# A change to a kernel

A Trainium2 kernel in raw Bass. Each change is traced through the code before it is run; then its result is given, and at the end why.

## The inputs

From the reference program:

~~~python
kernel_name = 'mk_cond_resid_d1_seqx_r2_8d1098'
_drawn_inputs = setup_inputs
def setup_inputs(seed: int=0):
    np.random.seed(seed)
    _w = jnp.asarray
    def _rec_inputs():
        import jax
        import jax.numpy as jnp
        _rk = jax.random.key(seed)
        x = -0.0003929 + 0.9999 * jax.random.normal(jax.random.fold_in(_rk, 1), (64, 128, 2048), jnp.float32)
        _lenS = 128 - jax.random.randint(jax.random.fold_in(_rk, 7), (64,), 0, max(1, 128 // 4) + 1, jnp.int32)
        _lenS2 = 128 - jax.random.randint(jax.random.fold_in(_rk, 8), (64,), 0, max(1, 128 // 4) + 1, jnp.int32)
        itok_B_8_3872 = jax.random.randint(jax.random.fold_in(_rk, 11), (64,), 8, 3873, jnp.int32)
        return (x, itok_B_8_3872)
    x, itok_B_8_3872 = _rec_inputs()
    def _L0_cond_setup():
        import math
        import jax, jax.numpy as jnp
        import numpy as np
        H, N, B, L = (128, 64, 16, 2048)
        DT_MIN, DT_MAX = (0.001, 0.1)
        def _get_kernel(log_dt, C, log_A_real, A_imag, length):
            Cc = C[..., 0] + 1j * C[..., 1]
            dt = jnp.exp(log_dt)
            A = -jnp.exp(log_A_real) + 1j * A_imag
            dtA = A * dt[:, None]
            P = dtA[:, :, None] * jnp.arange(length, dtype=jnp.float32)
            Cs = Cc * (jnp.exp(dtA) - 1.0) / A
            K = 2.0 * jnp.einsum('hn,hnl->hl', Cs, jnp.exp(P)).real
            return K
        key = jax.random.key(seed)
        ks = jax.random.split(key, 6)
        u = jax.random.normal(ks[0], (B, H, L), dtype=jnp.float32)
        length = jax.random.randint(ks[1], (B,), 0, L)
        log_dt = jax.random.uniform(ks[2], (H,), dtype=jnp.float32) * (math.log(DT_MAX) - math.log(DT_MIN)) + math.log(DT_MIN)
        C = jax.random.normal(ks[3], (H, N, 2), dtype=jnp.float32)
        log_A_real = jnp.log(0.5 * jnp.ones((H, N), dtype=jnp.float32))
        A_imag = math.pi * jnp.broadcast_to(jnp.arange(N, dtype=jnp.float32), (H, N))
        D = jax.random.normal(ks[4], (H,), dtype=jnp.float32)
        return {'u': u, 'length': length, 'log_dt': log_dt, 'C': C, 'log_A_real': log_A_real, 'A_imag': A_imag, 'D': D}
    _L0_cond_all = _L0_cond_setup()
    _L0_cond_in = {k: v for k, v in _L0_cond_all.items() if k in ('log_dt', 'C', 'log_A_real', 'A_imag', 'D')}
    del _L0_cond_all
    return {'x': x, 'itok_B_8_3872': itok_B_8_3872, 'L0_cond_log_dt': _L0_cond_in['log_dt'], 'L0_cond_C': _L0_cond_in['C'], 'L0_cond_log_A_real': _L0_cond_in['log_A_real'], 'L0_cond_A_imag': _L0_cond_in['A_imag'], 'L0_cond_D': _L0_cond_in['D']}
def setup_inputs(seed=0):
    import zlib
    import numpy as np
    out = dict(_drawn_inputs(seed))
    spreads = {'L0_cond_log_A_real': (-0.6931471824645996, 0.2)}
    factors = {}
    for name, (base, spread) in spreads.items():
        noise = np.random.default_rng([zlib.crc32(name.encode()), seed]).standard_normal(out[name].shape)
        drawn = base * np.exp(spread * noise) if base else spread * noise
        out[name] = jnp.asarray(drawn.astype(out[name].dtype))
    for name, factor in factors.items():
        out[name] = (out[name] * factor).astype(out[name].dtype)
    return out
~~~

## The kernel

This version passes the check below. Parts that the changes do not touch are left out, as marked.

~~~python
import math
from contextlib import ExitStack
import concourse.bass as bass
from concourse import mybir
ALU = mybir.AluOpType
ACT = mybir.ActivationFunctionType
F32 = mybir.dt.float32
F32R = mybir.dt.float32r
I32 = mybir.dt.int32
B, H, L, N = 64, 128, 2048, 64
P = 128
BLK = 128
CHUNK = 2 * BLK
HALF = L // 2
CPH = HALF // CHUNK
NC = 2 * CPH
SQ = 16
SLOTS = 6
GROUPS = H // SLOTS
KROW = 384
PAD = BLK - 1
POWERS = [2 ** k for k in range(11)]
NPOW = len(POWERS)
# ... lines 24 to 43 stand in the diff
        def sb(name, shape, dt=F32):
            return ctx.enter_context(nc.sbuf_tensor(name, shape, dt))
        def sem(name):
            return ctx.enter_context(nc.semaphore(name))
        krows = nc.dram_tensor("krows", [H, KROW], F32)
# ... lines 49 to 51 left out
        dall = sb("dall", [P, H])
        dsel = sb("dsel", [P, 1])
        ilen = sb("ilen", [P, 1], I32)
        flen = sb("flen", [P, 1])
        ex0 = sb("ex0", [P, 1 + N])
        wide = sb("wide", [P, 3 * NPOW * N])
# ... lines 58 to 78 stand in the diff
        xall = sb("xall", [P, SLOTS, HALF])
        xs = [xall[:, i, :] for i in range(SLOTS)]
        room = sb("room", [P, 8, NC * B])
# ... lines 82 to 92 left out
        pf = [sb("pf0", [P, 2, CHUNK]), room[:, 7].rearrange("p (a q) -> p a q", a=2)]
        fhi = [sb(f"fhi{i}", [P, CHUNK], F32R) for i in range(2)]
        flo = [sb(f"flo{i}", [P, CHUNK], F32R) for i in range(2)]
        traw = [sb(f"traw{i}", [P, CHUNK]) for i in range(2)]
        thi = [sb(f"thi{i}", [P, CHUNK], F32R) for i in range(2)]
        tlo = [sb(f"tlo{i}", [P, CHUNK], F32R) for i in range(2)]
        npn = NPOW * N
        def view(t, a=0):
            return t[:, a:a + npn].rearrange("p (k n) -> p k n", n=N)
# ... lines 102 to 110 stand in the diff
            return ctx.enter_context(nc.psum_tensor(name, [P, 512], F32))
        xt = [bank("xt_even"), bank("xt_odd")]
# ... lines 113 to 118 stand in the diff
        s_prm = sem("s_prm")
        s_ca = sem("s_ca")
        s_len = sem("s_len")
        s_pool0 = sem("s_pool0")
# ... lines 123 to 127 left out
        s_lam = sem("s_lam")
        s_ex0 = sem("s_ex0")
# ... lines 130 to 151 stand in the diff
        s_tr = sem("s_tr")
        s_et = sem("s_et")
# ... lines 154 to 168 left out
        s_ulo = sem("s_ulo")
# ... lines 170 to 173 left out
        s_elo = sem("s_elo")
        s_eod = sem("s_eod")
        s_fhi = sem("s_fhi")
        s_flo = sem("s_flo")
        s_thi = sem("s_thi")
        s_tlo = sem("s_tlo")
        s_pred = sem("s_pred")
        s_pf = sem("s_pf")
        x_v = x.rearrange("b h (m f t) -> h f b m t", f=2, t=CHUNK)
        o_v = out.rearrange("b h (m f t) -> h f b m t", f=2, t=CHUNK)
        def groups(eng, body):
            for j in range(SLOTS):
                body(0, j)
            with eng.Fori(1, GROUPS - 1) as g:
                for j in range(SLOTS):
                    body(g, j)
            for h in range((GROUPS - 1) * SLOTS, H):
                body(h // SLOTS, h % SLOTS)
# ... lines 192 to 195 left out
        def chan(g, j):
            return g * SLOTS + j
        def chunks(t):
# ... lines 199 to 232 stand in the diff
            sp.dma_start(prm[:, 0:1], log_dt.rearrange("(h a) -> h a", a=1)).then_inc(s_prm, 16)
            sp.dma_start(prm[:, 1:1 + N], log_A_real).then_inc(s_prm, 16)
            sp.dma_start(cin[:], C.rearrange("h n c -> h (n c)")).then_inc(s_ca, 16)
            sp.dma_start(aim[:], A_imag).then_inc(s_ca, 16)
            sp.dma_start(dall[:], D.rearrange("(a h) -> a h", a=1).broadcast_to([P, H])).then_inc(s_len, 16)
            for f in range(2):
                sp.dma_start(ilen[f * B:(f + 1) * B, :], length.rearrange("(b a) -> b a", a=1)).then_inc(s_len, 16)
# ... lines 240 to 243 left out
            def store(g, j, m=slice(0, CPH)):
                for f in range(2):
                    sp.dma_start(o_v[chan(g, j), f, :, m],
                                 xs[j][f * B:(f + 1) * B, :].rearrange("p (m t) -> p m t", t=CHUNK)[:, m]
                                 ).then_inc(s_out[j], 16)
# ... lines 249 to 269 stand in the diff
                if exists(g, j, 2):
                    sp.wait_ge(s_intra, h + 1)
                    load_t(*on(g, j, 2))
# ... lines 273 to 279 stand in the diff
                sp.wait_ge(s_pred, 2 * H - 1 + part)
                store(*last, slice(part * CPH // 2, (part + 1) * CPH // 2))
            for j in range(SLOTS):
                sp.wait_ge(s_out[j], 32 * len(range(j, H, SLOTS)) + (32 if j == last[1] else 0))
        @block.gpsimd
        def _(pool):
            done = [0]
            def link(ins):
                done[0] += 1
                ins.then_inc(s_gp, 1)
                pool.wait_ge(s_gp, done[0])
            link(pool.memset(zpad[:], 0.0))
            link(pool.memset(ident[:], 0.0))
            link(pool.affine_select(out=ident[:], in_=ident[:], compare_op=ALU.not_equal, fill=1.0, base=0,
# ... lines 294 to 299 stand in the diff
            c_re = cin[:].rearrange("p (n c) -> p c n", c=2)[:, 0, :]
# ... lines 301 to 307 stand in the diff
            link(pool.tensor_tensor(t3, c_im, ar, ALU.mult))
            link(pool.tensor_tensor(g_im, c_re, ai, ALU.mult))
            link(pool.tensor_tensor(g_im, g_im, t3, ALU.add))
            pool.wait_ge(s_norm, 2)
            pool.tensor_tensor(g_re, g_re, norm, ALU.mult).then_inc(s_g, 1)
            pool.tensor_tensor(g_im, g_im, norm, ALU.mult).then_inc(s_g, 1)
# ... lines 314 to 338 stand in the diff
                    pool.wait_ge(s_y, 2 * chan(g, j) - 2)
                pool.tensor_tensor(flo[j % 2][:], pf[j % 2][:, 1, ::-1], fhi[j % 2][:].bitcast(F32),
                                   ALU.subtract).then_inc(s_flo, 1)
            def t_low(g, j):
                pool.wait_ge(s_thi, chan(g, j) + 1)
                pool.tensor_tensor(tlo[j % 2][:], traw[j % 2][:, ::-1], thi[j % 2][:].bitcast(F32),
# ... lines 345 to 355 stand in the diff
                if exists(g, j, -2):
# ... lines 357 to 368 stand in the diff
        @block.scalar
        def _(act):
            def copy(dst, src):
                return act.activation(dst, src, ACT.Copy)
            def x_high(g, j):
                act.wait_ge(s_tr, 2 * chan(g, j) + 1)
                copy(uhi[j % 3][:], xt[0][:]).then_inc(s_uhi, 1)
            def x_odd(g, j):
                act.wait_ge(s_tr, 2 * chan(g, j) + 2)
                copy(uod[j % 3][:], xt[1][:]).then_inc(s_uod, 1)
            act.wait_ge(s_arg, 1)
            for k in range(1, len(POWERS[::2])):
                act.activation(arg[:, k, :], arg[:, 0, :], ACT.Copy, scale=float(POWERS[2 * k])).then_inc(s_arg, 1)
# ... lines 382 to 385 left out
            act.activation(sn.rearrange("p k n -> p (k n)"), flat, ACT.Sin)
            act.activation(sh.rearrange("p k n -> p (k n)"), flat, ACT.Sin, scale=0.5).then_inc(s_sin, 1)
# ... lines 388 to 407 stand in the diff
            def e_odd(g, j):
                copy(eod[j % 2][:], e_bank(j)[:, P:2 * P]).then_inc(s_eod, 1)
            def f_high(g, j):
                act.wait_ge(s_pf, chan(g, j) + 1)
                if exists(g, j, -2):
                    act.wait_ge(s_y, 2 * chan(g, j) - 2)
                copy(fhi[j % 2][:], pf[j % 2][:, 1, ::-1]).then_inc(s_fhi, 1)
            def t_high(g, j):
                act.wait_ge(s_t[j % 2], 16 * (chan(g, 0) // 2 + j // 2 + 1))
                copy(thi[j % 2][:], traw[j % 2][:, ::-1]).then_inc(s_thi, 1)
# ... lines 418 to 429 left out
            def z_high(g, j):
                act.wait_ge(s_states, chan(g, j) + 1)
                copy(zhi[j % 2][:, B:], vb[j % 2][:, B:NC * B]).then_inc(s_zhi, 1)
            def slot(g, j):
                here, one, two = (g, j), on(g, j, 1), on(g, j, 2)
                has0, has1, has2 = exists(g, j, 0), exists(g, j, 1), exists(g, j, 2)
                if has0:
                    turn_evens(*here)
                if has1:
# ... lines 439 to 444 stand in the diff
                if has2:
# ... lines 446 to 456 stand in the diff
            groups(act, slot)
        @block.vector
        def _(dve):
            done = [0]
            def link(ins):
                done[0] += 1
                ins.then_inc(s_dve, 1)
                dve.wait_ge(s_dve, done[0])
            def less(dst, src, high):
                return dve.tensor_tensor(dst, src, high.bitcast(F32), ALU.subtract)
            def x_low(g, j):
                dve.wait_ge(s_uhi, chan(g, j) + 1)
                less(ulo[j % 3][:], xt[0][:], uhi[j % 3][:]).then_inc(s_ulo, 1)
# ... lines 470 to 490 left out
            def combine(lo, hi):
                m, s, f, re, im, t = (v[:, lo:hi, :] for v in (mag, sh, sn, lre, lim, view(q1)))
                link(dve.scalar_tensor_tensor(out=t, in0=s, scalar=-2.0, in1=s, op0=ALU.mult, op1=ALU.mult))
                dve.tensor_tensor(im, m, f, ALU.mult)
                link(dve.tensor_tensor(t, m, t, ALU.mult))
                dve.tensor_tensor(re, m, t, ALU.add).then_inc(s_lam, 1)
# ... lines 497 to 521 left out
            def take_turns(ins):
                done[0] += 1
                ins.then_inc(s_dve, 1)
                dve.wait_ge(s_dve, done[0] - 1)
            n = len(POWERS[::2]) * N
            k, r, q, src = whole[:, 0:n], q2[:, 0:n], q3[:, 0:n], arg[:, 0:len(POWERS[::2]), :].rearrange("p k n -> p (k n)")
            for step in range(5):
                take_turns(reduced_angle(step))
                if step == 0:
                    dve.wait_ge(s_arg, len(POWERS[::2]))
# ... lines 532 to 548 stand in the diff
            l1i = lim[:, 0, :]
            dve.wait_ge(s_g, 2)
            dve.tensor_tensor(t1, l1i, g_im, ALU.mult)
            dve.tensor_tensor(t3, l1i, g_re, ALU.mult)
# ... lines 553 to 601 stand in the diff
            def choose(g, j, part):
                a = part * 512
                dve.memset(tick[:, part:part + 1], 0.0)
                dve.copy_predicated(xs[j][:, a:a + 512], mask[:, a:a + 512], yb[j % 2][part][:]).then_inc(s_pred, 1)
# ... lines 606 to 633 left out
            def slot(g, j):
                h = chan(g, j)
                here, one, two, back = (g, j), on(g, j, 1), on(g, j, 2), on(g, j, -1)
                has0, has1, has2, hasb = exists(g, j, 0), exists(g, j, 1), exists(g, j, 2), exists(g, j, -1)
# ... lines 638 to 644 left out
                if has1:
                    pairs(*one)
                if has0:
                    z_low(*here)
# ... lines 649 to 659 stand in the diff
                dve.wait_ge(s_y, 2 * H - 1 + part)
                choose((H - 1) // SLOTS, (H - 1) % SLOTS, part)
        @block.tensor
        def _(pe):
            pe.wait_ge(s_pool0, 1)
            def keep_warm(n, bank):
                for _ in range(n):
                    pe.transpose(bank[:, 0:P], ident[:], ident[:])
            def turn_x(g, j, par):
# ... lines 669 to 671 left out
                for c in range(CPH):
                    b = 2 * c + par
                    mm = pe.transpose(xt[par][:, c * P:(c + 1) * P], xs[j][:, b * BLK:(b + 1) * BLK], ident[:])
# ... lines 675 to 701 left out
            def toep_even(g, j, c):
                k, b = j % 2, slice(c * P, (c + 1) * P)
                if c == 0:
                    if exists(g, j, -1):
                        pe.wait_ge(s_tlo, chan(g, j))
                    else:
                        pe.wait_ge(s_tlo0, 1)
                    if exists(g, j, -2):
                        pe.wait_ge(s_pred, 2 * chan(g, j) - 2)
                three(y_cols(g, j, c), uhi[j % 3][:, b], ulo[j % 3][:, b], thi[k][:], tlo[k][:], c % 2 == 0, False)
            def toep_odd(g, j, c):
                k, b = j % 2, slice(c * P, (c + 1) * P)
                mm = pe.matmul(y_cols(g, j, c)[:, BLK:2 * BLK], uod[j % 3][:, b], traw[k][:, :BLK - 1:-1], start=False,
                               stop=False, skip_group_check=True)
                if c == CPH - 1:
                    mm.then_inc(s_intra, 1)
            def from_state(g, j, c):
# ... lines 719 to 722 left out
                mm = three(y_cols(g, j, c), zhi[k][:, b], zlo[k][:, b], fhi[k][:], flo[k][:], False, c % 2 == 1)
                if c % 2:
                    mm.then_inc(s_y, 1)
            def slot(g, j):
                here, one, two = (g, j), on(g, j, 1), on(g, j, 2)
                has0, has1, has2 = exists(g, j, 0), exists(g, j, 1), exists(g, j, 2)
                if has1:
                    chunk_sums(*one)
# ... lines 731 to 804 stand in the diff
_INS = ['x', 'itok_B_8_3872', 'L0_cond_log_dt', 'L0_cond_C', 'L0_cond_log_A_real', 'L0_cond_A_imag', 'L0_cond_D']
def kernel(**inputs):
# ... lines 807 to 820 left out
~~~

## The check

Each version is built for the chip and then run in the instruction-level simulator with its race detector on. The run must end, and the outputs must be finite and agree with the reference within bounds. A version can fail by a data race, a semaphore race, a deadlock, NaN or inf, wrong values, a read of memory that it has not written, or a refusal by the build. The simulator fills memory that was never written with NaN and refuses most reads of bytes that still belong to an earlier tile. The race detector takes semaphore waits and drains, with what follows from them, as order. Queue order serves between TensorE's matmuls and transposes, except in the row-tile case below; on another engine it does not order a compute instruction's write after an earlier compute instruction's read, whatever the distance. It also counts as data races, when nothing orders them, two engines on one PSUM bank and 32-partition quadrant, reads included; two matmuls from different row tiles of one tiling mode into one bank and quadrant; and two Pool instructions in which different Q7 cores both read or both write the same 16 partitions, the cores being counted from each operand's start partition. A wait on an engine's compute instruction covers its earlier compute instructions. Most reads of SBUF or PSUM bytes last written under another tensor's name are refused, padding included.

## Change 1, to the kernel above

~~~diff
--- before.py
+++ after.py
@@ -24,20 +24,20 @@
 R_POW = POWERS.index(CHUNK)
 A_POW = POWERS.index(SQ)
 EVERY = (NC - 1) * B
-XSPLIT = 40
 BANKS = 5
-STEPS = [("bsel", 8), ("bsel", 12), ("Yk", 8), ("Yk", 12), ("Y2", 8), ("Y2", 12), ("Y1", 8), ("Y1", 12),
-         ("Yk", 0), ("Yk", 4), ("bsel", 0), ("bsel", 4), ("Y1", 0), ("Y1", 4), ("Y2", 0), ("Y2", 4),
-         ("K", 0), ("K", 4), ("K", 8), ("K", 12),
-         ("B1", 8), ("B1", 12), ("B2", 8), ("B2", 12), ("B1", 0), ("B1", 4), ("B2", 0), ("B2", 4),
-         ("X1", 8), ("X1", 12), ("X2", 8), ("X2", 12), ("X1", 0), ("X1", 4), ("X2", 0), ("X2", 4), ("R", 0), ("R", 4)]
-FOR_K = [t for t, (name, _) in enumerate(STEPS) if name in ("bsel", "Yk")]
+STEPS = [("R", 0), ("R", 1),
+         ("B1", 12), ("B2", 12), ("X1", 12), ("X2", 12), ("Y1", 12), ("Y2", 12),
+         ("B1", 8), ("B2", 8), ("X1", 8), ("X2", 8), ("Y1", 8), ("Y2", 8),
+         ("Y1", 0), ("Y1", 4), ("Y2", 0), ("Y2", 4),
+         ("B1", 0), ("B1", 4), ("X1", 0), ("X1", 4),
+         ("B2", 0), ("B2", 4), ("X2", 0), ("X2", 4),
+         ("K", 0), ("K", 1), ("K", 2), ("K", 3)]
 T_K = STEPS.index(("K", 0))
-T_R = STEPS.index(("R", 0))
-T_END = len(STEPS)
-WARM_TABLES, WARM_LOOP = 32, 18
-BY_VECTOR = [STEPS.index(k) for k in [("B2", 4), ("X1", 12), ("X2", 12), ("X1", 4),
-                                          ("X2", 4), ("R", 0), ("R", 4)]]
+K_GROUPS = [range(0, 1), range(1, 5), range(5, 9), range(9, 13), range(13, 16)]
+SIGNED = ("X2", "Y1")
+ROWS = ("B1", "B2", "X1", "Y1")
+BY_VECTOR = [STEPS.index(k) for k in [("X1", 0), ("B2", 0), ("X2", 0)]]
+WARM = 16
 def s4d_kernel(nc, x, length, log_dt, C, log_A_real, A_imag, D, out):
     ctx = ExitStack()
     with ctx:
@@ -58,21 +58,21 @@
         em1 = sb("em1", [P, N])
         small = sb("small", [P, 7, N])
         lre_flat = sb("lre", [P, NPOW * N])
-        NY = sb("NY", [P, SQ, 3, N])
-        NR = sb("NR", [P, 3, 4, N])
+        NXY = sb("NXY", [P, SQ, 2, 3, N])
+        mag_flat = sb("mag", [P, NPOW * N])
+        NR = sb("NR", [P, 2, 3, 2, N])
+        sgn = sb("sgn", [P, 2])
         ksb = sb("ksb", [P, SQ, P])
         ident = sb("ident", [P, P])
-        W1 = sb("W1", [P, 2, SQ, H])
+        W1 = sb("W1", [P, 2, H, SQ])
         W2 = sb("W2", [P, 2, SQ, H])
-        B1 = sb("B1", [P, SQ, H])
-        B2 = sb("B2", [P, SQ, H])
-        Yk = sb("Yk", [P, H, SQ])
+        B1 = sb("B1", [P, H, SQ])
+        B2 = sb("B2", [P, H, SQ])
         q1 = sb("q1", [P, NPOW * N])
         q2 = sb("q2", [P, NPOW * N])
         q3 = sb("q3", [P, NPOW * N])
         q4 = sb("q4", [P, NPOW * N])
         RV = sb("RV", [P, 8, H])
-        bsel = sb("bsel", [P, SQ, H])
         tick = sb("tick", [P, 2])
         zpad = sb("zpad", [P, PAD])
         mask = sb("mask", [P, HALF], I32)
@@ -102,9 +102,9 @@
         arg = view(q4)
         lre = view(lre_flat[:])
         NB = room[:].rearrange("p s t -> p (s t)").rearrange("p (i c n) -> p i c n", i=SQ, n=N)
-        NX = xall[:, 3:SLOTS, :].rearrange("p s t -> p (s t)").rearrange("p (i c n) -> p i c n", i=SQ, n=N)
-        w2_flat = W2[:].rearrange("p a i h -> p (a i h)")
-        mag, sn, sh = (view(w2_flat, q * npn) for q in range(3))
+        mag = view(mag_flat[:])
+        sn, sh = (view(ksb[:].rearrange("p g t -> p (g t)"), q * npn) for q in range(2))
+        nb_temps = [xall[:, 4 + q // 2, q % 2 * (HALF // 2):(q % 2 + 1) * (HALF // 2)] for q in range(4)]
         ang, lim = view(wide), view(wide, npn)
         whole = wide[:, 2 * npn:3 * npn]
         def bank(name):
@@ -113,6 +113,8 @@
         vb = [bank(f"v{i}") for i in range(2)]
         yb = [[bank(f"y{i}{k}") for k in range(2)] for i in range(2)]
         pro = [vb[0], vb[1], yb[0][0], yb[0][1], yb[1][0]]
+        k_banks = [pro[(T_K + k) % BANKS] for k in range(4)] + [yb[1][1]]
+        w0 = yb[1][1][:, CHUNK:CHUNK + 4 * SQ].rearrange("p (w a b) -> p w a b", w=2, a=2)
         turns = yb[1][1][:, 0:2 * 4 * N].rearrange("p (c k n) -> p c k n", c=2, n=N)
         l1r, norm, g_re, g_im, t1, t2, t3 = (small[:, i, :] for i in range(7))
         ar, ai = ex0[:, 1:1 + N], aim[:]
@@ -130,22 +132,26 @@
         s_norm = sem("s_norm")
         s_g = sem("s_g")
         s_nb = sem("s_nb")
-        s_ny = sem("s_ny")
-        s_nx = sem("s_nx")
-        s_nxp = sem("s_nxp")
+        s_nxy = sem("s_nxy")
         s_turns = sem("s_turns")
         s_tlo0 = sem("s_tlo0")
-        s_yneg = sem("s_yneg")
-        s_xneg = sem("s_xneg")
+        s_xdup = sem("s_xdup")
+        s_xydup = sem("s_xydup")
+        s_blate = sem("s_blate")
         s_bdup = sem("s_bdup")
         s_fill = [sem(f"s_fill{b}") for b in range(BANKS)]
         s_free = [sem(f"s_free{b}") for b in range(BANKS)]
         s_rot = sem("s_rot")
+        s_kfill = sem("s_kfill")
+        s_ksb = sem("s_ksb")
         s_kfin = sem("s_kfin")
+        s_w0 = sem("s_w0")
         s_xini = sem("s_xini")
         s_gpa = sem("s_gpa")
         s_kz = sem("s_kz")
-        s_kd = sem("s_kd")
+        s_kd_first = sem("s_kd_first")
+        s_kd_eight = sem("s_kd_eight")
+        s_kd_rest = sem("s_kd_rest")
         s_x = [sem(f"s_x{i}") for i in range(SLOTS)]
         s_out = [sem(f"s_out{i}") for i in range(SLOTS)]
         s_t = [sem(f"s_t{i}") for i in range(2)]
@@ -199,34 +205,47 @@
             return t[:, 0:NC * B].rearrange("p (c b) -> p c b", b=B)
         def exists(g, j, d):
             return not isinstance(g, int) or 0 <= chan(g, j) + d < H
-        def half(n):
-            return slice(SQ // 2, SQ) if n == 0 else slice(0, SQ // 2)
-        def level(eng, link, table, re, im, turn, temps, k, lo=0, hi=N):
+        def level(eng, link, table, turn, temps, k):
             m = 2 ** k
             old, new = slice(SQ - m, SQ), slice(SQ - 2 * m, SQ - m)
-            c, s = (t[:, lo:hi].unsqueeze(1).broadcast_to([P, m, hi - lo]) for t in turn)
-            rc, is_, rs, ic = (t[:, 0:(hi - lo) * m].rearrange("p (m n) -> p m n", m=m) for t in temps)
-            eng.tensor_tensor(rc, table[:, old, re, lo:hi], c, ALU.mult)
-            eng.tensor_tensor(is_, table[:, old, im, lo:hi], s, ALU.mult)
-            eng.tensor_tensor(rs, table[:, old, re, lo:hi], s, ALU.mult)
-            link(eng.tensor_tensor(ic, table[:, old, im, lo:hi], c, ALU.mult))
-            eng.tensor_tensor(table[:, new, re, lo:hi], rc, is_, ALU.subtract)
-            return eng.tensor_tensor(table[:, new, im, lo:hi], rs, ic, ALU.add)
-        def minus(eng, table, n):
-            return eng.tensor_scalar(table[:, half(n), 2, :], table[:, half(n), 0, :], -1.0, None, ALU.mult)
+            re, im, re_new, im_new = table(old, 0), table(old, 1), table(new, 0), table(new, 1)
+            rest = list(re.shape)[2:]
+            if len(rest) == 2:
+                c, s = (t.unsqueeze(1).unsqueeze(1).broadcast_to([P, m] + rest) for t in turn)
+                rc, is_, rs, ic = (t[:, 0:2 * m * N].rearrange("p (m a n) -> p m a n", m=m, a=2) for t in temps)
+            else:
+                c, s = (t.unsqueeze(1).broadcast_to([P, m] + rest) for t in turn)
+                rc, is_, rs, ic = (t[:, 0:m * N].rearrange("p (m n) -> p m n", m=m) for t in temps)
+            eng.tensor_tensor(rc, re, c, ALU.mult)
+            eng.tensor_tensor(is_, im, s, ALU.mult)
+            eng.tensor_tensor(rs, re, s, ALU.mult)
+            link(eng.tensor_tensor(ic, im, c, ALU.mult))
+            eng.tensor_tensor(re_new, rc, is_, ALU.subtract)
+            return eng.tensor_tensor(im_new, rs, ic, ALU.add)
         def filled(eng, t):
             eng.wait_ge(s_fill[t % BANKS], t // BANKS + 1)
         def four(t):
+            name, i = STEPS[t]
+            if name == "R":
+                return pro[t % BANKS][:, 0:3 * H].rearrange("p (k h) -> p k h", h=H)
+            if name in ROWS:
+                return pro[t % BANKS][:].rearrange("p (h i) -> p h i", i=4)
             return pro[t % BANKS][:].rearrange("p (i h) -> p i h", h=H)
         def place(t):
-            table, i = STEPS[t]
-            if table == "K":
-                return ksb[:, i:i + 4, :]
-            if table == "Yk":
-                return Yk[:, :, i:i + 4].rearrange("p h i -> p i h")
-            whole = {"Y1": W1[:, 1], "Y2": W2[:, 1], "X1": W1[:, 0], "X2": W2[:, 0], "B1": B1[:], "B2": B2[:],
-                     "bsel": bsel[:], "R": RV[:]}[table]
-            return whole[:, i:i + 4, :]
+            name, i = STEPS[t]
+            if name == "R":
+                return RV[:, i:6:2, :]
+            if name in ROWS:
+                return {"B1": B1[:], "B2": B2[:], "X1": W1[:, 0], "Y1": W1[:, 1]}[name][:, :, i:i + 4]
+            return W2[:, 1 if name == "Y2" else 0, i:i + 4, :]
+        def sign(t):
+            return {("R", 1): sgn[:, 1:2]}.get(STEPS[t], sgn[:, 0:1] if STEPS[t][0] in SIGNED else None)
+        def tables_placed(eng):
+            for t in range(T_K - BANKS, T_K):
+                eng.wait_ge(s_free[t % BANKS], t // BANKS + 1)
+        def k_part(k):
+            g = K_GROUPS[k]
+            return ksb[:, g[0]:g[-1] + 1, :], k_banks[k][:, 0:len(g) * P].rearrange("p (g t) -> p g t", t=P)
         block = ctx.enter_context(nc.Block())
         @block.sync
         def _(sp):
@@ -249,21 +268,27 @@
             def load_t(g, j):
                 src = bass.AP(krows.ap().tensor, chan(g, j) * KROW, [[1, P], [1, CHUNK]])
                 sp.dma_start(traw[j % 2][:], src).then_inc(s_t[j % 2], 16)
-            for j in range(3):
+            def store_k(c, g, done):
+                dst = bass.AP(krows.ap().tensor, (8 * g[0] + c) * KROW, [[SQ, SQ], [8 * KROW, len(g)], [1, SQ]])
+                sp.dma_start(dst, ksb[c * SQ:(c + 1) * SQ, g[0]:g[-1] + 1, c * SQ:(c + 1) * SQ]).then_inc(done, 16)
+            for j in range(4):
                 load_x(0, j)
             sp.wait_ge(s_pool0, 1)
             sp.dma_start(krows.ap()[:, CHUNK:CHUNK + PAD], zpad[:]).then_inc(s_kz, 16)
             sp.wait_ge(s_kfin, 1)
-            for c in range(8):
-                dst = bass.AP(krows.ap().tensor, c * KROW, [[SQ, SQ], [8 * KROW, SQ], [1, SQ]])
-                sp.dma_start(dst, ksb[c * SQ:(c + 1) * SQ, :, c * SQ:(c + 1) * SQ]).then_inc(s_kd, 16)
+            for c in range(2):
+                store_k(c, range(0, 1), s_kd_first)
             sp.wait_ge(s_kz, 16)
-            sp.wait_ge(s_kd, 16 * 8)
+            sp.wait_ge(s_kd_first, 16 * 2)
             for j in range(2):
                 load_t(0, j)
+            for c in range(2, 8):
+                store_k(c, range(0, 1), s_kd_eight)
+            sp.wait_ge(s_kd_eight, 16 * 6)
             def slot(g, j):
                 h = chan(g, j)
-                if exists(g, j, 3):
+                start = isinstance(g, int) and g == 0
+                if exists(g, j, 3) and not (start and j == 0):
                     if exists(g, j, -3):
                         sp.wait_ge(s_out[(j + 3) % SLOTS], 32 * on(g, j, 3)[0])
                     load_x(*on(g, j, 3))
@@ -273,7 +298,13 @@
                 if exists(g, j, -1):
                     sp.wait_ge(s_pred, 2 * h)
                     store(*on(g, j, -1))
-            filled(sp, T_END - 1)
+                if start and j == 0:
+                    sp.wait_ge(s_kfin, 2)
+                    for c in range(8):
+                        store_k(c, range(1, SQ), s_kd_rest)
+                if start and j == SLOTS - 1:
+                    sp.wait_ge(s_kd_rest, 16 * 8)
+            tables_placed(sp)
             groups(sp, slot)
             last = ((H - 1) // SLOTS, (H - 1) % SLOTS)
             for part in range(2):
@@ -294,6 +325,10 @@
                                     pattern=[[-1, P]], channel_multiplier=1))
             link(pool.iota(mask[0:B, :], pattern=[[2 * CHUNK, CPH], [1, CHUNK]], base=0, channel_multiplier=0))
             link(pool.iota(mask[B:P, :], pattern=[[2 * CHUNK, CPH], [1, CHUNK]], base=CHUNK, channel_multiplier=0))
+            pool.memset(sgn[0:N, 0:1], 1.0)
+            pool.memset(sgn[N:P, 0:1], -1.0)
+            pool.memset(sgn[0:N, 1:2], -1.0)
+            link(pool.memset(sgn[N:P, 1:2], 1.0))
             pool.engine_nop().then_inc(s_pool0, 1)
             pool.wait_ge(s_ex0, 1)
             pool.wait_ge(s_ca, 16 * 2)
@@ -301,7 +336,8 @@
             c_im = cin[:].rearrange("p (n c) -> p c n", c=2)[:, 1, :]
             pool.tensor_tensor(t1, ar, ar, ALU.mult)
             link(pool.tensor_tensor(t2, ai, ai, ALU.mult))
-            pool.tensor_tensor(norm, t1, t2, ALU.add).then_inc(s_norm, 1)
+            link(pool.tensor_tensor(norm, t1, t2, ALU.add))
+            pool.tensor_scalar(norm, norm, 0.5, None, ALU.mult).then_inc(s_norm, 1)
             link(pool.tensor_tensor(t3, c_im, ai, ALU.mult))
             link(pool.tensor_tensor(g_re, c_re, ar, ALU.mult))
             link(pool.tensor_tensor(g_re, t3, g_re, ALU.subtract))
@@ -314,25 +350,19 @@
             pool.memset(NB[:, SQ - 1, 1, :], 1.0)
             link(pool.memset(NB[:, SQ - 1, 2, :], 0.0))
             pool.wait_ge(s_lam, 1)
-            room_x = W1[:, 0].rearrange("p i h -> p (i h)")
-            temps = [room_x[:, q * SQ // 2 * N:(q + 1) * SQ // 2 * N] for q in range(4)]
             fine = [(lre[:, k], lim[:, k]) for k in range(4)]
-            link(level(pool, link, NB, 1, 2, fine[0], temps, 0))
-            link(level(pool, link, NB, 1, 2, fine[1], temps, 1))
-            level(pool, link, NB, 1, 2, fine[2], temps, 2).then_inc(s_nb, 1)
-            pool.wait_ge(s_nb, 1)
-            level(pool, link, NB, 1, 2, fine[3], temps, 3).then_inc(s_nb, 1)
-            pool.wait_ge(s_nb, 2)
-            for n in range(2):
-                pool.tensor_copy(NB[:, half(n), 0, :], NB[:, half(n), 1, :]).then_inc(s_bdup, 1)
-                pool.tensor_copy(NB[:, half(n), 3, :], NB[:, half(n), 2, :]).then_inc(s_bdup, 1)
-            pool.wait_ge(s_nx, 1)
-            part = SQ // 2 * (N - XSPLIT)
-            temps = [wide[:, a:a + part] for a in (0, part, 2 * npn, 2 * npn + part)]
-            level(pool, link, NX, 0, 1, (lre[:, A_POW + 3], lim[:, A_POW + 3]), temps, 3, XSPLIT,
-                  N).then_inc(s_nxp, 1)
-            for t in range(T_R - BANKS, T_R):
-                pool.wait_ge(s_free[t % BANKS], t // BANKS + 1)
+            def b_table(i, c):
+                return NB[:, i, 1 + c, :]
+            link(level(pool, link, b_table, fine[0], nb_temps, 0))
+            for k in range(1, 4):
+                level(pool, link, b_table, fine[k], nb_temps, k).then_inc(s_nb, 1)
+                pool.wait_ge(s_nb, k)
+            late = slice(0, SQ // 2)
+            pool.tensor_copy(NB[:, late, 0, :], NB[:, late, 1, :]).then_inc(s_blate, 1)
+            pool.tensor_copy(NB[:, late, 3, :], NB[:, late, 2, :]).then_inc(s_blate, 1)
+            pool.wait_ge(s_nxy, 4)
+            pool.tensor_copy(NXY[:, late, 0, 2, :], NXY[:, late, 0, 0, :]).then_inc(s_xdup, 1)
+            tables_placed(pool)
             def f_low(g, j):
                 pool.wait_ge(s_fhi, chan(g, j) + 1)
                 if exists(g, j, -2):
@@ -345,11 +375,11 @@
                                    ALU.subtract).then_inc(s_tlo, 1)
             def channel(g, j):
                 h, k = chan(g, j), j % 2
-                w1 = W1[:, :, :, h].unsqueeze(3).broadcast_to([P, 2, SQ, SQ])
+                w1 = W1[:, :, h, :].unsqueeze(3).broadcast_to([P, 2, SQ, SQ])
                 w2 = W2[:, :, :, h].unsqueeze(3).broadcast_to([P, 2, SQ, SQ])
-                b1 = B1[:, :, h].unsqueeze(1).unsqueeze(1).broadcast_to([P, 2, SQ, SQ])
-                b2 = B2[:, :, h].unsqueeze(1).unsqueeze(1).broadcast_to([P, 2, SQ, SQ])
-                if exists(g, j, -1):
+                b1 = B1[:, h, :].unsqueeze(1).unsqueeze(1).broadcast_to([P, 2, SQ, SQ])
+                b2 = B2[:, h, :].unsqueeze(1).unsqueeze(1).broadcast_to([P, 2, SQ, SQ])
+                if exists(g, j, -2):
                     pool.wait_ge(s_pf, h)
                 pool.tensor_tensor(tw1[:], w1, b1, ALU.mult).then_inc(s_gpa, 1)
                 pool.tensor_tensor(tw2[:], w2, b2, ALU.mult).then_inc(s_gpa, 1)
@@ -357,12 +387,14 @@
                     f_low(*on(g, j, -2))
                     pool.wait_ge(s_et, h - 1)
                     pool.wait_ge(s_flo, h - 1)
-                pool.wait_ge(s_gpa, 2 * h + 2)
+                else:
+                    pool.wait_ge(s_pf, 1)
+                pool.wait_ge(s_gpa, 2 * h)
                 pool.tensor_tensor(pf[k][:], tw1[:].rearrange("p a b c -> p a (b c)"),
                                    tw2[:].rearrange("p a b c -> p a (b c)"), ALU.subtract).then_inc(s_pf, 1)
                 if exists(g, j, -2) and exists(g, j, -3):
                     t_low(*on(g, j, -2))
-            groups(pool, channel)
+            groups(pool, lambda g, j: channel(g, j) if exists(g, j, -1) else None)
             for h in (H - 2, H - 1):
                 f_low(h // SLOTS, h % SLOTS)
                 t_low(h // SLOTS, h % SLOTS)
@@ -388,20 +420,43 @@
             act.wait_ge(s_lam, 1)
             copy(turns[:, 0], lre[:, A_POW:A_POW + 4, :])
             copy(turns[:, 1], lim[:, A_POW:A_POW + 4, :]).then_inc(s_turns, 1)
-            copy(NX[:, SQ - 1, 0, :], lre[:, 0, :])
-            copy(NX[:, SQ - 1, 1, :], lim[:, 0, :]).then_inc(s_xini, 1)
+            copy(NXY[:, SQ - 1, 0, 0, :], lre[:, 0, :])
+            copy(NXY[:, SQ - 1, 0, 1, :], lim[:, 0, :]).then_inc(s_xini, 1)
+            for c, part in enumerate((lre, lim)):
+                copy(NR[:, c], part[:, R_POW:, :].unsqueeze(2).broadcast_to([P, 3, 2, N])).then_inc(s_rot, 1)
+            act.wait_ge(s_pool0, 1)
             def take(first, last):
-                for t in range(first, last + 1):
+                for t in range(STEPS.index(first), STEPS.index(last) + 1):
                     if t not in BY_VECTOR:
                         filled(act, t)
-                        copy(place(t), four(t)).then_inc(s_free[t % BANKS], 1)
-            take(0, STEPS.index(("Y1", 4)))
-            act.wait_ge(s_lam, 2)
-            take(STEPS.index(("Y2", 0)), T_R - 1)
-            copy(NR[:, :, 0, :], lre[:, R_POW:, :]).then_inc(s_rot, 1)
-            copy(NR[:, :, 1, :], lre[:, R_POW:, :]).then_inc(s_rot, 1)
-            act.activation(NR[:, :, 2, :], lim[:, R_POW:, :], ACT.Copy, scale=-1.0).then_inc(s_rot, 1)
-            copy(NR[:, :, 3, :], lim[:, R_POW:, :]).then_inc(s_rot, 1)
+                        if sign(t) is None:
+                            copy(place(t), four(t)).then_inc(s_free[t % BANKS], 1)
+                        else:
+                            act.activation(place(t), four(t), ACT.Copy, scale=sign(t)).then_inc(s_free[t % BANKS], 1)
+            def double_b(i):
+                copy(NB[:, i, 0::3, :], NB[:, i, 1:3, :]).then_inc(s_bdup, 1)
+            def double_xy(i, table):
+                copy(NXY[:, i, table, 2, :], NXY[:, i, table, 0, :]).then_inc(s_xydup, 1)
+            take(("R", 0), ("R", 1))
+            for k, i in enumerate((12, 8)):
+                four_i = slice(i, i + 4)
+                act.wait_ge(s_nb, k + 1)
+                double_b(four_i)
+                take(("B1", i), ("B2", i))
+                act.wait_ge(s_nxy, k + 1)
+                double_xy(four_i, slice(0, 2))
+                take(("X1", i), ("Y2", i))
+            act.wait_ge(s_nxy, 3)
+            double_xy(slice(0, SQ // 2), 1)
+            take(("Y1", 0), STEPS[T_K - 1])
+            tables_placed(act)
+            copy(w0[:, 0], W1[:, :, 0, :])
+            copy(w0[:, 1], W2[:, :, :, 0]).then_inc(s_w0, 1)
+            def k_copy(k):
+                act.wait_ge(s_kfill, k + 1)
+                copy(*k_part(k)).then_inc(s_ksb, 1)
+            k_copy(1)
+            k_copy(2)
             def e_high(g, j):
                 act.wait_ge(s_et, chan(g, j) + 1)
                 copy(ehi[j % 2][:], e_bank(j)[:, 0:P]).then_inc(s_ehi, 1)
@@ -439,6 +494,8 @@
                     f_high(*one)
                     turn_odds(*one)
                     if has0:
+                        if not exists(g, j, -1):
+                            k_copy(4)
                         t_high(*one)
                 if has0:
                     z_high(*here)
@@ -446,11 +503,13 @@
                     x_high(*two)
                     e_high(*two)
                     e_odd(*two)
+                if has1 and not has0:
+                    k_copy(3)
+                    t_high(*one)
                 if has1:
                     turn_pairs(*one)
                 if has2:
                     x_odd(*two)
-            t_high(0, 0)
             e_high(0, 0)
             e_odd(0, 0)
             slot(-1, SLOTS - 1)
@@ -532,17 +591,20 @@
                 take_turns(reduced(step, k, r, src))
             link(dve.tensor_scalar(flat, flat, 3.1415925, -3.1415925, ALU.min, ALU.max))
             dve.engine_nop().then_inc(s_ang, 1)
-            x_low(0, 0)
             series(q, k, r, k)
             dve.wait_ge(s_norm, 1)
-            dve.reciprocal(norm, norm)
+            dve.reciprocal(norm, norm).then_inc(s_norm, 1)
             link(times_two_k(mag[:, 0:NPOW:2, :], q.rearrange("p (k n) -> p k n", n=N),
                              k.rearrange("p (k n) -> p k n", n=N)))
-            dve.tensor_scalar(norm, norm, 2.0, None, ALU.mult).then_inc(s_norm, 1)
             link(dve.tensor_tensor(mag[:, 1:NPOW:2, :], mag[:, 0:NPOW - 1:2, :], mag[:, 0:NPOW - 1:2, :], ALU.mult))
             dve.wait_ge(s_sin, 1)
-            combine(0, R_POW)
+            combine(0, NPOW)
+            dve.wait_ge(s_len, 48)
+            dve.wait_ge(s_pool0, 1)
+            dve.tensor_copy(flen[:], ilen[:])
+            dve.tensor_reduce(dsel[:], ident[:, SQ - 1:P:SQ], mybir.AxisListType.X, ALU.add)
             link(dve.tensor_tensor(q[:, 0:N], q[:, 0:N], k[:, 0:N], ALU.mult))
+            dve.tensor_scalar(dall[:], dall[:], 1.0, dsel[:, 0:1], ALU.add, ALU.mult)
             link(dve.scalar_tensor_tensor(out=em1[:], in0=k[:, 0:N], scalar=-1.0, in1=q[:, 0:N],
                                           op0=ALU.add, op1=ALU.add))
             dve.wait_ge(s_lam, 1)
@@ -553,49 +615,64 @@
             link(dve.tensor_tensor(l1r, em1[:], q1[:, 0:N], ALU.add))
             dve.tensor_tensor(t2, l1r, g_re, ALU.mult)
             link(dve.tensor_tensor(l1r, l1r, g_im, ALU.mult))
-            dve.tensor_tensor(NY[:, SQ - 1, 1, :], t2, t1, ALU.add)
-            link(dve.tensor_tensor(NY[:, SQ - 1, 0, :], t3, l1r, ALU.subtract))
+            dve.tensor_tensor(NXY[:, SQ - 1, 1, 0, :], t2, t1, ALU.add)
+            dve.tensor_tensor(NXY[:, SQ - 1, 1, 1, :], t3, l1r, ALU.subtract)
+            x_low(0, 0)
             dve.wait_ge(s_turns, 1)
             dve.wait_ge(s_uod, 1)
             temps = [xt[0], q2, xt[1], q4]
             coarse = [(turns[:, 0, k], turns[:, 1, k]) for k in range(4)]
-            link(level(dve, link, NY, 1, 0, coarse[0], temps, 0))
-            link(level(dve, link, NY, 1, 0, coarse[1], temps, 1))
-            level(dve, link, NY, 1, 0, coarse[2], temps, 2).then_inc(s_ny, 1)
-            dve.wait_ge(s_ny, 1)
-            minus(dve, NY, 0).then_inc(s_yneg, 1)
-            level(dve, link, NY, 1, 0, coarse[3], temps, 3).then_inc(s_ny, 1)
-            dve.wait_ge(s_ny, 2)
-            minus(dve, NY, 1).then_inc(s_yneg, 1)
-            combine(R_POW, NPOW)
+            def both(i, c):
+                return NXY[:, i, :, c, :]
+            def y_table(i, c):
+                return NXY[:, i, 1, c, :]
+            def x_table(i, c):
+                return NXY[:, i, 0, c, :]
             dve.wait_ge(s_xini, 1)
-            link(level(dve, link, NX, 0, 1, coarse[0], temps, 0))
-            link(level(dve, link, NX, 0, 1, coarse[1], temps, 1))
-            level(dve, link, NX, 0, 1, coarse[2], temps, 2).then_inc(s_nx, 1)
-            dve.wait_ge(s_nx, 1)
-            minus(dve, NX, 0).then_inc(s_xneg, 1)
-            level(dve, link, NX, 0, 1, coarse[3], temps, 3, 0, XSPLIT).then_inc(s_nx, 1)
-            dve.wait_ge(s_nx, 2)
-            dve.wait_ge(s_nxp, 1)
-            minus(dve, NX, 1).then_inc(s_xneg, 1)
-            dve.wait_ge(s_len, 48)
-            dve.wait_ge(s_pool0, 1)
-            dve.tensor_copy(flen[:], ilen[:])
-            link(dve.tensor_reduce(dsel[:], ident[:, SQ - 1:P:SQ], mybir.AxisListType.X, ALU.add))
-            link(dve.tensor_scalar(dall[:], dall[:], 1.0, dsel[:, 0:1], ALU.add, ALU.mult))
-            k0 = ksb[:].rearrange("p g (c i) -> p g c i", i=SQ)[:, :, :, SQ - 1]
-            for t in range(T_K, T_K + 4):
-                dve.wait_ge(s_free[t % BANKS], t // BANKS + 1)
-            dve.tensor_tensor(k0, k0, dall[:].rearrange("p (g c) -> p g c", c=8), ALU.add).then_inc(s_kfin, 1)
+            dve.wait_ge(s_ulo, 1)
+            link(level(dve, link, both, coarse[0], temps, 0))
+            level(dve, link, both, coarse[1], temps, 1).then_inc(s_nxy, 1)
+            dve.wait_ge(s_nxy, 1)
+            level(dve, link, both, coarse[2], temps, 2).then_inc(s_nxy, 1)
+            dve.wait_ge(s_nxy, 2)
+            level(dve, link, y_table, coarse[3], temps, 3).then_inc(s_nxy, 1)
+            dve.wait_ge(s_nxy, 3)
+            level(dve, link, x_table, coarse[3], temps, 3).then_inc(s_nxy, 1)
             for t in BY_VECTOR:
                 filled(dve, t)
-                dve.tensor_copy(place(t), four(t)).then_inc(s_free[t % BANKS], 1)
+                if sign(t) is None:
+                    dve.tensor_copy(place(t), four(t)).then_inc(s_free[t % BANKS], 1)
+                else:
+                    dve.tensor_scalar(place(t), four(t), sign(t), None, ALU.mult).then_inc(s_free[t % BANKS], 1)
+            def k_first(g):
+                return (ksb[:, g, :].rearrange("p g (c i) -> p g c i", i=SQ)[:, :, :, SQ - 1],
+                        dall[:].rearrange("p (g c) -> p g c", c=8)[:, g, :])
+            def add_d(g):
+                k0, d = k_first(g)
+                dve.tensor_tensor(k0, k0, d, ALU.add).then_inc(s_kfin, 1)
+            dve.wait_ge(s_kfill, 1)
+            link(dve.tensor_copy(*k_part(0)))
+            add_d(slice(0, 1))
+            pair = [P, 2, SQ, SQ]
+            w1, w2 = (w0[:, q].unsqueeze(3).broadcast_to(pair) for q in range(2))
+            b1, b2 = (b[:, 0, :].unsqueeze(1).unsqueeze(1).broadcast_to(pair) for b in (B1, B2))
+            prod1, prod2 = (t[:, 0:2 * CHUNK].rearrange("p (a b c) -> p a b c", a=2, b=SQ) for t in (xt[0], q2))
+            dve.wait_ge(s_w0, 1)
+            tables_placed(dve)
+            dve.tensor_tensor(prod1, w1, b1, ALU.mult)
+            link(dve.tensor_tensor(prod2, w2, b2, ALU.mult))
+            dve.tensor_tensor(pf[0][:], prod1.rearrange("p a b c -> p a (b c)"),
+                              prod2.rearrange("p a b c -> p a (b c)"), ALU.subtract).then_inc(s_pf, 1)
+            def masked(n):
+                part = mask[:, n * 512:(n + 1) * 512]
+                link(dve.tensor_scalar(part, part, flen[:, 0:1], None, ALU.is_lt))
             for k in range(2):
                 dve.memset(zhi[k][:, 0:B].bitcast(F32), 0.0)
                 dve.memset(zlo[k][:, 0:B].bitcast(F32), 0.0)
-            dve.wait_ge(s_thi, 1)
-            less(tlo[0][:], traw[0][:, ::-1], thi[0][:]).then_inc(s_tlo0, 1)
-            link(dve.tensor_scalar(mask[:], mask[:], flen[:, 0:1], None, ALU.is_lt))
+            masked(0)
+            def t_low_first():
+                dve.wait_ge(s_thi, 1)
+                less(tlo[0][:], traw[0][:, ::-1], thi[0][:]).then_inc(s_tlo0, 1)
             def e_low(g, j):
                 dve.wait_ge(s_eod, chan(g, j) + 1)
                 less(elo[j % 2][:], e_bank(j)[:, 0:P], ehi[j % 2][:]).then_inc(s_elo, 1)
@@ -649,11 +726,15 @@
                 if has2:
                     x_low(*two)
                     e_low(*two)
+                if has1 and not has0:
+                    t_low_first()
                 if has1:
                     fours(*one)
+                if has0 and not exists(g, j, -1):
+                    dve.wait_ge(s_ksb, len(K_GROUPS) - 1)
+                    add_d(slice(1, SQ))
             e_low(0, 0)
-            for t in range(T_R, T_END):
-                dve.wait_ge(s_free[t % BANKS], t // BANKS + 1)
+            masked(1)
             slot(-1, SLOTS - 1)
             groups(dve, slot)
             for part in range(2):
@@ -731,74 +812,82 @@
                 if has2:
                     turn_x(*two, 0)
                     turn_x(*two, 1)
-                if has0 and exists(g, j, -1):
+                if has0 and not exists(g, j, -1):
+                    k_products(4)
+                if has0:
                     for c in range(2):
                         toep_even(*here, c)
                         toep_odd(*here, c)
                 if has2:
+                    if has0 and not exists(g, j, -1):
+                        pe.wait_ge(s_ksb, len(K_GROUPS) - 1)
                     turn_e(*two)
+                    if not has0:
+                        k_products(3)
                 if has0:
                     for c in range(2, CPH):
                         toep_even(*here, c)
                         toep_odd(*here, c)
                     for c in range(CPH):
                         from_state(*here, c)
-            natural = {"Y1": (NY, 1), "Yk": (NY, 1), "Y2": (NY, 0), "X1": (NX, 0), "X2": (NX, 1), "B1": (NB, 0),
-                       "B2": (NB, 2), "bsel": (NB, 1)}
+            def source(t, r):
+                name, i = STEPS[t]
+                if name == "R":
+                    return NR[:, i, r]
+                if name in ("B1", "B2"):
+                    a = 0 if name == "B1" else 2
+                    return NB[:, i + r, a:a + 2, :]
+                a = 0 if name in ("X1", "Y1") else 1
+                return NXY[:, i + r, 0 if name[0] == "X" else 1, a:a + 2]
             def turn(first, last):
-                for t in range(first, last + 1):
-                    name, i = STEPS[t]
+                for t in range(STEPS.index(first), STEPS.index(last) + 1):
                     if t >= BANKS:
                         pe.wait_ge(s_free[t % BANKS], t // BANKS)
-                    for r in range(4):
-                        if name == "R":
-                            n = min(i + r, 5)
-                            src = NR[:, n // 2, 2 * (n % 2):2 * (n % 2) + 2, :]
-                        else:
-                            table, plane = natural[name]
-                            src = table[:, i + r, plane:plane + 2, :]
-                        mm = pe.transpose(pro[t % BANKS][:, r * P:(r + 1) * P], src.rearrange("p c n -> p (c n)"),
-                                          ident[:])
+                    for r in range(3 if STEPS[t][0] == "R" else 4):
+                        dst = pro[t % BANKS][:, r * P:(r + 1) * P]
+                        if STEPS[t][0] in ROWS:
+                            dst = pro[t % BANKS][:, r:512:4]
+                        mm = pe.transpose(dst, source(t, r).rearrange("p c n -> p (c n)"), ident[:])
                     mm.then_inc(s_fill[t % BANKS], 1)
+            def k_products(k):
+                if k < 4:
+                    t = T_K + k
+                    pe.wait_ge(s_free[t % BANKS], t // BANKS)
+                if k == 4:
+                    pe.wait_ge(s_elo, 1)
+                    pe.wait_ge(s_eod, 1)
+                for n, g in enumerate(K_GROUPS[k]):
+                    o = k_banks[k][:, n * P:(n + 1) * P]
+                    for rows, b in ((slice(0, N), B1), (slice(N, P), B2)):
+                        mm = pe.matmul(o, W1[rows, 1, 8 * g:8 * g + 8, :].rearrange("p c i -> p (c i)"), b[rows, 8 * g:8 * g + 8, :].rearrange("p c i -> p (c i)"),
+                                       start=b is B1, stop=b is B2, skip_group_check=True)
+                mm.then_inc(s_kfill, 1)
             turn_x(0, 0, 0)
             turn_x(0, 0, 1)
-            pe.wait_ge(s_lam, 1)
-            keep_warm(WARM_TABLES, pro[BANKS - 1])
-            pe.wait_ge(s_nb, 1)
-            turn(0, 1)
-            pe.wait_ge(s_yneg, 1)
-            turn(2, 7)
-            pe.wait_ge(s_yneg, 2)
-            turn(8, 9)
-            pe.wait_ge(s_nb, 2)
-            turn(10, 15)
-            for t in FOR_K:
-                pe.wait_ge(s_free[t % BANKS], t // BANKS + 1)
-            for g in range(H // 8):
-                t = T_K + g // 4
-                if g % 4 == 0:
-                    pe.wait_ge(s_free[t % BANKS], t // BANKS)
-                mm = pe.matmul(pro[t % BANKS][:, (g % 4) * P:(g % 4 + 1) * P],
-                               Yk[:, 8 * g:8 * g + 8, :].rearrange("p c i -> p (c i)"),
-                               bsel[:, :, 8 * g:8 * g + 8].rearrange("p i c -> p c i"), start=True, stop=True)
-                if g % 4 == 3:
-                    mm.then_inc(s_fill[t % BANKS], 1)
+            pe.wait_ge(s_rot, 2)
+            turn(("R", 0), ("R", 1))
+            keep_warm(WARM, pro[BANKS - 1])
+            pe.wait_ge(s_bdup, 1)
+            turn(("B1", 12), ("B2", 12))
+            pe.wait_ge(s_xydup, 1)
+            turn(("X1", 12), ("Y2", 12))
             pe.wait_ge(s_bdup, 2)
-            turn(T_K + 4, T_K + 7)
-            pe.wait_ge(s_bdup, 4)
-            turn(T_K + 8, T_K + 11)
-            pe.wait_ge(s_xneg, 1)
-            turn(T_K + 12, T_K + 15)
-            pe.wait_ge(s_xneg, 2)
-            turn(T_K + 16, T_R - 1)
-            pe.wait_ge(s_rot, 4)
-            turn(T_R, T_END - 1)
-            for t in range(T_END - BANKS, T_END):
-                pe.wait_ge(s_free[t % BANKS], t // BANKS + 1)
-            keep_warm(WARM_LOOP, vb[1])
-            for c in range(2):
-                toep_even(0, 0, c)
-                toep_odd(0, 0, c)
+            turn(("B1", 8), ("B2", 8))
+            pe.wait_ge(s_xydup, 2)
+            turn(("X1", 8), ("Y2", 8))
+            pe.wait_ge(s_xydup, 3)
+            turn(("Y1", 0), ("Y2", 4))
+            pe.wait_ge(s_blate, 1)
+            turn(("B1", 0), ("B1", 4))
+            pe.wait_ge(s_nxy, 4)
+            turn(("X1", 0), ("X1", 4))
+            pe.wait_ge(s_blate, 2)
+            turn(("B2", 0), ("B2", 4))
+            pe.wait_ge(s_xdup, 1)
+            turn(("X2", 0), ("X2", 4))
+            tables_placed(pe)
+            for k in range(3):
+                k_products(k)
             turn_e(0, 0)
             slot(-1, SLOTS - 1)
             groups(pe, slot)
~~~

### Trace

**Step 1. The diff, in order.**
- Constants: `STEPS` becomes 30 entries, `T_K` = 26. `XSPLIT`, `FOR_K` and `T_R` go. `K_GROUPS`, `SIGNED`, `ROWS` and a three-entry `BY_VECTOR` come.
- Buffers: `NXY` replaces `NY`/`NX`. `mag_flat` and `sgn` are new, and `NR` is reshaped. `W1[:, a]`, `B1` and `B2` become channel-major. `Yk` and `bsel` go.
- Views: `sn`/`sh` move to `ksb`, and `nb_temps` sits in `xall` slots 4 and 5. `k_banks` and `w0` (in `yb[1][1]`) are new.
- Semaphores: `s_nxy`, `s_xdup`, `s_xydup`, `s_blate`, `s_kfill`, `s_ksb`, `s_w0` and three `s_kd_*`.
- Helpers: `level` takes table functions; `place`, `four`, `sign`, `tables_placed`, `k_part`.
- SP: four early x loads, and K stored in pieces.
- Pool: `sgn`, halved norm, NB levels, late copies, and channel 0 skipped.
- ACT: NR early, doubling copies, signed takes, `w0`, `k_copy`.
- DVE: one combine, paired levels, K's first part, channel 0's products, split mask.
- PE: new `turn`, and `k_products` with two 64-row matmuls per group.

**Step 2. Bank rotation.** Transposes t = 0..25 use `pro[t % 5]`. `turn` waits `s_free[t % BANKS]` for `t // BANKS`: t = 5 wants bank 0 at 1, t = 13 wants bank 3 at 2, t = 25 wants bank 0 at 5. `BY_VECTOR` is t = 20, 22, 24; every other t is freed by ACT. Each refill follows the previous free, so increments by two engines on one count are ordered through PE. `tables_placed` asks t = 21..25: banks 1 to 4 at 5 and bank 0 at 6. Those are the full totals.

**Step 3. Do the signs still give the same algebra?** The old planes gave Y1 = (re, -im), X2 = (im, -re). Now `source` gives (re, im) for Y1 and (im, re) for X2, and `sgn[:, 0]` is +1 on partitions 0..63 and -1 on 64..127. The results match. Y2 = (im, re) and X1 = (re, im) are unsigned, as before. B1 = (re, re) and B2 = (im, im).
The old K was (re, -im)·(re, im). The new one sums Y1 rows 0..63 with B1 (re·re) and Y1 rows 64..127 with B2 (-im·im). The value is the same. For R, r = 0..2 of `NR[:, i, r]` gives re,re for i = 0 and im,im with sign (-1, +1) for i = 1. `place` puts these at RV rows i, i+2, i+4, matching the old order.
Norm: halved, then inverted, equals inverted times two.

**Step 4. `sgn` writers.** Four Pool memsets, on partition halves and different columns. The last is linked, then `s_pool0` rises. ACT waits `s_pool0` before `take`; DVE waits it before its signed copy. The reads are covered.

**Step 5. NB and its temporaries.** `nb_temps` covers `xall` slots 4 and 5, and SP preloads only slots 0..3. Slot 4 is loaded in SP's `slot(0, 1)`, after `tables_placed(sp)`, which depends on the NB transposes and hence on the levels. ACT doubles rows 12..15 after `s_nb` 1 and rows 8..11 after 2. Pool doubles rows 0..7 after `s_nb` 3. The source rows are written by then and the ranges are disjoint.

**Step 6. DVE levels.** `temps = [xt[0], q2, xt[1], q4]`: each final subtract or add pairs one PSUM with one SBUF input, and each product pairs `turns` (PSUM) with NXY (SBUF). That keeps to VectorE's single PSUM tensor input. The largest temporary is 2·4·64 = 512 or 8·64 = 512 columns, one bank. `x_low` reads `xt[0]` before the levels overwrite it, and `dve.wait_ge(s_ulo, 1)` closes that.

**Step 7. `w0` over `turns`.** `turns` fills all 512 columns of `yb[1][1]`; `w0` takes 256..319. ACT writes `w0` after `tables_placed(act)`. That includes DVE's take of t = 24, later than every DVE read of `turns`. DVE reads `w0` after `s_w0` and raises `s_pf` afterwards. `turn_e`'s waits are left out. `k_products(4)` writes columns 0..383 after `s_elo` 1, which DVE raises after the `w0` reads. That order holds.

**Step 8. K products.** `k_banks` are `vb[1]`, `yb[0][0]`, `yb[0][1]`, `yb[1][0]`, `yb[1][1]`, with 1, 4, 4, 4 and 3 groups of 128 columns. They fit.
For k = 0, g = 0, the loop is `for rows, b in ((slice(0, N), B1), (slice(N, P), B2))`. The first matmul has lhsT `W1[0:64, 1, 0:8, :]`, rhs `B1[0:64, 0:8, :]`, start=True. The second has lhsT `W1[64:128, ...]`, rhs `B2[64:128, ...]`, start=False. Both write `o = k_banks[0][:, 0:128]`, all four quadrants of `vb[1]`.
What orders the second after the first? The contraction is 64 rows in each, so the array is used in 64-row tiles. The tensor engine page of the Trainium skill takes the row tile from the operands' start partition: 0 for one, 64 for the other. These are two row tiles of one tiling mode.
The PSUM page says different row tiles may not access one bank at the same time and that software must synchronise them; it measured the collision error or silently wrong sums. Queue order is no cover across row tiles under the check. The printed body has no `wait_ge` between the two `pe.matmul` calls. The only increment is `mm.then_inc(s_kfill, 1)` after the whole k, and PE never waits on it.

**Step 9. Middle and last trips.** For k = 1, g = 1..4, rows 64..127 of g = 1 are followed by rows 0..63 of g = 2 into the same bank at other columns. That is the same pairing again. k = 4, g = 13..15 repeats it in `yb[1][1]`. Disjoint columns do not help, since the rule goes by bank and quadrant. The old K used one 128-row matmul per group, so this pairing is new.

**Step 10. Does the start flag or build stop it sooner?** Each group's pair completes before the next `start=True`, so cleared bits cost nothing in queue order. Operands are contiguous 128-column fp32 runs starting at partition 0 or 64 on both sides. No refusal shows.

**Step 11. K stores and progress.** `store_k` for g = 0 covers channels 0..7. `load_t(0, 0)` and `load_t(0, 1)` follow `s_kd_first` 32. Channels 2..7 follow `s_kd_eight` 96. Channel 8 is loaded in `slot(1, 0)`, after `s_kd_rest` 128.
In `slot(-1, 5)` PE issues `k_products(3)`, ACT then does `k_copy(3)` and `t_high`, and DVE runs `t_low_first`. In `slot(0, 0)`, `k_products(4)` precedes ACT's `k_copy(4)`, and DVE waits `s_ksb` 4. SP's `s_kfin` 2 comes from DVE without needing SP's later stores. No cycle is seen.

**Step 12. Weighing.** The algebra, bank rotation and store order hold. The pair of 64-row matmuls at partitions 0 and 64 into one bank, with no wait between, is present on every schedule and first met in `k_products(0)`. The forecast is a data race between TensorE row tiles on PSUM `vb[1]`.

Verdict before the run: it fails with a data race (chance of passing: 8 in 100).

### Result

The version failed with a data race.

~~~text
PsumBankConflict: PSUM bank conflict (core 0): PE WRITE(v1) and the earlier PE WRITE(v1) both use PSUM bank 3, partitions 0-31, and nothing orders them: the earlier instruction is PE instruction #127 and engine PE is only synchronized with PE instructions through #126. PSUM collision: two Tensor Engine matmuls from different row tiles (stationary operands at SBUF partitions 0 and 64, tiling mode 64x128) write the same PSUM bank quadrant (partitions 0-127 and 0-127) without ordering. The PE array runs different row tiles of one tiling mode concurrently; on trn2 this is NRT error 1004 (PSUM_COLLISION) at 4 or more fp32 columns per matmul and silently wrong sums at 1-2 columns.
Prior Instruction I-2696 :  PE Matmult wait:S[s_free1]>=5 out=[dt.float32@v1_set:[[512, 128], [1, 128]]] in=[dt.float32@B1_set:[[2048, 64], [1, 128]], dt.float32@W1_set+2048:[[4096, 64], [1, 128]]] start_tensor_calc=True stop_tensor_calc=False tile_size=(64, 128) tile_position=(0, 0) 
Current Instruction I-2697 :  PE Matmult out=[dt.float32@v1_set:[[512, 128], [1, 128]]] in=[dt.float32@B2_set+131072:[[2048, 64], [1, 128]], dt.float32@W1_set+264192:[[4096, 64], [1, 128]]] start_tensor_calc=False stop_tensor_calc=True tile_size=(64, 128) tile_position=(64, 0)  update:S[s_kfill]++1
~~~

## Trying a fix

Step 8 found this fault. PE instruction #127 is `k_products(0)`'s B1 matmul at SBUF partition 0. The current one is its B2 partner at partition 64; both write `v1`, bank 3, and nothing orders them. Step 9's pairings get the same completion wait and bank-aware start flags.

~~~diff
--- before.py
+++ after.py
@@ -144,4 +144,5 @@
         s_rot = sem("s_rot")
         s_kfill = sem("s_kfill")
+        s_khalf = sem("s_khalf")
         s_ksb = sem("s_ksb")
         s_kfin = sem("s_kfin")
@@ -857,9 +858,13 @@
                     pe.wait_ge(s_elo, 1)
                     pe.wait_ge(s_eod, 1)
-                for n, g in enumerate(K_GROUPS[k]):
-                    o = k_banks[k][:, n * P:(n + 1) * P]
-                    for rows, b in ((slice(0, N), B1), (slice(N, P), B2)):
+                final = len(K_GROUPS[k]) - 1
+                for rows, b in ((slice(0, N), B1), (slice(N, P), B2)):
+                    if b is B2:
+                        mm.then_inc(s_khalf, 1)
+                        pe.wait_ge(s_khalf, k + 1)
+                    for n, g in enumerate(K_GROUPS[k]):
+                        o = k_banks[k][:, n * P:(n + 1) * P]
                         mm = pe.matmul(o, W1[rows, 1, 8 * g:8 * g + 8, :].rearrange("p c i -> p (c i)"), b[rows, 8 * g:8 * g + 8, :].rearrange("p c i -> p (c i)"),
-                                       start=b is B1, stop=b is B2, skip_group_check=True)
+                                       start=b is B1 and n == 0, stop=b is B2 and n == final, skip_group_check=True)
                 mm.then_inc(s_kfill, 1)
             turn_x(0, 0, 0)
~~~

Each bank receives all its row-0 matmuls, then a wait on the last one, then its row-64 matmuls. The five calls run in order, so `s_khalf` reaches `k + 1`. One start clears the bank's bits; later first-pass groups overwrite and the second pass adds. PE waits only on itself, so no cycle arises. The risk is a later race, hidden so far, in left-out waits around the reused banks; a pass is likely. Chance of passing: 82 in 100.

The patched version passed the check.

The run confirms the forecast: the row-tile collision is gone and no later race shows; the patched version was not run on a chip. The patch cures the fault in all five `k_products` calls and keeps the two-table K products. Each bank's second pass now waits for its first; the overlap that this takes away is the collision itself. Step 9's pairings need only the ordering. The start flags had to change because the patch also runs all of a bank's row-0 matmuls first, where a `start` on a later group would clear the bits of the earlier groups' partial sums. No run tested the wait or the new start and stop flags alone.

## Why change 1 failed

Queue order does not order matmuls from different row tiles of one tiling mode that write one bank and quadrant; the check says so, and the PSUM page of the Trainium skill leaves that ordering to software. Before the change, one 128-row matmul per group (`Yk` against `bsel`) kept K in a single row tile.

The fault is real on a chip: that page measured the collision error at four or more fp32 columns, and these matmuls have 128.

The trace in hindsight. The forecast was right, and step 8 decided it. The recounts in step 2 hold: `T_K` 26, `BY_VECTOR` 20, 22 and 24, and `tables_placed` at 5 for banks 1 to 4 and 6 for bank 0. Step 7 marks the waits of `turn_e` as left out. The failing run stopped at the first pair and so did not settle steps 9 and 11. The patched version ran the later groups and the K stores to the end and passed, which bears out the progress that step 11 argued; the later pairings of step 9 were never met without the wait.

To carry over. When two matmuls from different row tiles of one tiling mode write one PSUM bank and quadrant, check that a wait, directly or through another engine, or an explicit drain holds the second until the first is complete, whether they accumulate or write other columns. Splitting one full-height matmul into halves at different operand start partitions makes such a pair. TensorE queue order does not supply the wait.
